# A change to a kernel

A Trainium2 kernel in Tile for eight cores. Each change is traced through the code before it is run; then its result is given, and at the end why.

## The inputs

From the reference program:

~~~python
kernel_name = 'mk_hybrid_d1_jaxref_r4_74d2f4'
~~~

The reference program's inputs, by name, type and shape, before any split over the cores:

~~~text
L0_attn_a_X: bfloat16 [16, 512, 256]
L0_attn_a_Wq: bfloat16 [256, 1024]
L0_attn_a_Wk: bfloat16 [256, 1024]
L0_attn_a_Wv: bfloat16 [256, 1024]
L0_attn_a_Wpost: bfloat16 [1024, 256]
L0_attn_b_wq_w: bfloat16 [256, 256]
L0_attn_b_wq_b: bfloat16 [256]
L0_attn_b_wk_w: bfloat16 [256, 256]
L0_attn_b_wk_b: bfloat16 [256]
L0_attn_b_wv_w: bfloat16 [256, 256]
L0_attn_b_wv_b: bfloat16 [256]
L0_attn_b_wo_w: bfloat16 [256, 256]
L0_attn_b_wo_b: bfloat16 [256]
L0_ffn_W1: bfloat16 [1024, 256]
L0_ffn_b1: bfloat16 [1024]
L0_ffn_W2: bfloat16 [256, 1024]
L0_ffn_b2: bfloat16 [256]
~~~

## The kernel

This version passes the check below. Parts that the changes do not touch are left out, as marked.

~~~python
from contextlib import ExitStack
import ml_dtypes
import numpy as np
import concourse.bass as bass
import concourse.tile as tile
from concourse import mybir
from concourse.kernels.custom_comms.mesh import tile_mesh_allgather_device
F32 = mybir.dt.float32
BF16 = mybir.dt.bfloat16
F16 = mybir.dt.float16
ALU = mybir.AluOpType
ACTF = mybir.ActivationFunctionType
AX = mybir.AxisListType
NB = 2
EPS = 1e-05
def input_shard_spec():
    return {"L0_attn_a_X": (("core_a", "core_b", "hbm"), None, None)}
def _rope_tables():
# ... lines 19 to 23 left out
    sin = np.sin(ang).astype(np.float32)
    cos = np.cos(ang).astype(np.float32)
    tab = np.zeros((128, 4, 32), np.float32)
    for j in range(4):
        rows = np.arange(128) * 4 + j
        tab[:, j, 0:8] = cos[rows]
        tab[:, j, 8:16] = cos[rows]
# ... lines 31 to 37 stand in the diff
        self.tag, self.bufs, self.owner = tag, bufs, owner
        self.users = []
        self.t = None
    def get(self):
        if self.t is None:
            pool, shape, dt, tag, bufs = self.args
            self.t = pool.tile(shape, dt, name=tag, tag=tag, bufs=bufs)
        return self.t
# ... lines 46 to 173 stand in the diff
    rope_d = nc.inline_tensor(_rope_tables(), name="rope_c")
    X = ins["L0_attn_a_X"]
    out = outs[0]
    with ExitStack() as es:
        const = es.enter_context(tc.sbuf_pool(name="const", bufs=1))
        act = es.enter_context(tc.sbuf_pool(name="act", bufs=1))
        work = es.enter_context(tc.sbuf_pool(name="work", bufs=2))
        pss = es.enter_context(tc.psum_pool(name="pss", bufs=2))
        psm = es.enter_context(tc.psum_pool(name="psm", bufs=2))
        pmx = es.enter_context(tc.psum_pool(name="pmx", bufs=2))
        def mm_tile(dt=F32, cols=512, pool=None):
            if pool is pmx:
                return pmx.tile([128, cols], dt, name="mx", tag="mx")
            return psm.tile([128, cols], dt, name="mm", tag="mm")
        xb = []
        for b in range(NB):
            xb.append(act.tile([128, 4, 256], BF16, name=f"xb{b}"))
        eyeb = const.tile([128, 128], BF16, name="eyeb")
# ... lines 192 to 195 left out
        w12 = work.tile([128, 2, 2048], BF16, name="w12", tag="PT", bufs=4)
        b1n = const.tile([8, 128], BF16, name="b1n")
# ... lines 198 to 201 left out
        brow = const.tile([128, 5, 256], BF16, name="brow")
# ... lines 203 to 211 left out
        nc.sync.dma_start(out=xb[1][:], in_=X[1].rearrange("(p j) d -> p j d", j=4))
        nc.sync.dma_start(out=w12[:, 0, :].rearrange("p (k n) -> p k n", k=8), in_=kp("L0_ffn_W1"))
        nc.sync.dma_start(out=w12[:, 1, :].rearrange("p (k n) -> p k n", k=2), in_=kp("L0_ffn_W2"))
        nc.sync.dma_start(out=wpost[:], in_=kp("L0_attn_a_Wpost"))
        nc.sync.dma_start(out=b1n[:], in_=ins["L0_ffn_b1"].rearrange("(k p) -> k p", p=128))
# ... lines 217 to 221 left out
        for i, n in enumerate(("L0_attn_b_wq_b", "L0_attn_b_wk_b", "L0_attn_b_wv_b", "L0_attn_b_wo_b", "L0_ffn_b2")):
            nc.sync.dma_start(out=brow[:, i, :], in_=ins[n][:].partition_broadcast(128))
        eye = const.tile([128, 128], F16, name="eye")
        nc.vector.tensor_copy(eye[:], eyeb[:])
        mhalf = const.tile([128, 4], F32, name="mhalf")
        nc.gpsimd.memset(mhalf[:], -0.5)
        cmean = const.tile([128, 128], F32, name="cmean")
        nc.gpsimd.memset(cmean[:], -1.7 * 0.125 / 128.0 / 2.0 ** 0.5)
        o128 = const.tile([128, 128], BF16, name="o128")
        nc.gpsimd.memset(o128[:], 1.0 / 128.0)
        onesf = const.tile([128, 128], F32, name="onesf")
        nc.gpsimd.memset(onesf[:], 1.0)
        w1T = const.tile([128, 2, 1024], BF16, name="w1T")
# ... lines 235 to 245 stand in the diff
        ld_w12 = S.load(12500.0)
# ... lines 247 to 254 stand in the diff
            return _Tile(pss, [128, 2, 512], F32, "s", 2)
        owner = ["prep"]
        def wt(shape, dt, tag, bufs):
            return _Tile(work, shape, dt, tag, bufs, owner[0])
        def at(shape, dt, tag, bufs):
            return _Tile(act, shape, dt, tag, bufs, owner[0])
        def copy(eng, out_, in_):
            if eng == "ACT":
                nc.scalar.copy(out_, in_)
            else:
# ... lines 265 to 298 stand in the diff
                        srcs = [(f * 128, lambda pq=pq, f=f, hf=hf: pq[:, 1, f * 256 + hf * 128:f * 256 + hf * 128 + 128]) for f in range(8)]
                        dst = w1T[:, hf, :]
# ... lines 301 to 308 stand in the diff
            st = wt([128, 4, 6], F32, "bnst", 3)
            mv = wt([128, 4, 2], F32, "bnmv", 3)
            sm = wt([128, 3, 4], F32, "lnsm", 3)
            so = []
            for j in range(nj):
# ... lines 314 to 323 stand in the diff
                nc.gpsimd.tensor_scalar(out=sm[:, 2, 0:nj], in0=sm[:, 0, 0:nj], scalar1=-1.0, scalar2=None, op0=ALU.mult)
            pool_ok = not first
            no = op({"POOL": 380.0}, nmf, [ro], [mv, sm], bias=bias) if pool_ok else ro
            xo = []
            for j in range(nj):
                def fn(e, j=j):
                    if e == "POOL":
# ... lines 331 to 337 stand in the diff
            pt = mm(F16, 1024)
            srcs = [(k * 512 + j * 128, lambda j=j, k=k: xn[:, j0 + j, k * 128:(k + 1) * 128]) for j in range(nj) for k in range(2)]
            tp = transposes(pt, srcs, eye[:], xo, [pt, xn, xnT], bias=bias)
            def ev(e):
                copy(e, xnT[:, :, j0 * 128:(j0 + nj) * 128], pt[:].rearrange("p (k n) -> p k n", k=2)[:, :, 0:nj * 128])
            eo = op({"DVE": 70.0 + 133.0 * nj, "ACT": 60.0 + 213.0 * nj}, ev, [tp], [pt, xnT], bias=bias)
            return xo, eo
        state = [dict() for _ in range(NB)]
        def new_xn(b):
            return at([128, 4, 256], F16, f"xn{b}", 1), at([128, 2, 512], F16, f"xnT{b}", 1)
        def safe_scores(qkt, PT, h, i):
            ps = psm.tile([128, 512], F32, name="mm", tag="mm", bufs=4)
            nc.tensor.matmul(out=ps[:], lhsT=qkt[64 * h:64 * h + 64, 0, i * 128:(i + 1) * 128], rhs=qkt[64 * h:64 * h + 64, 1, :], start=True, stop=True)
            cm = work.tile([128, 2], F32, name="cm", tag="cm", bufs=3)
            nc.vector.tensor_reduce(out=cm[:, 0:1], in_=ps[:], axis=AX.X, op=ALU.max)
            nc.vector.tensor_scalar(out=cm[:, 1:2], in0=cm[:, 0:1], scalar1=-0.125, scalar2=None, op0=ALU.mult)
            pn = work.tile([128, 512], BF16, name="rt", tag="rt", bufs=2)
            nc.scalar.activation(out=pn[:], in_=ps[:], func=ACTF.Exp, bias=cm[:, 1:2], scale=0.125)
            pt = psm.tile([128, 512], BF16, name="mm", tag="mm", bufs=4)
            for j in range(4):
                nc.tensor.transpose(out=pt[:, j * 128:(j + 1) * 128], in_=pn[:, j * 128:(j + 1) * 128], identity=eyeb[:])
            nc.vector.tensor_copy(PT[:, :, h, i * 128:(i + 1) * 128], pt[:].rearrange("p (j n) -> p j n", j=4))
        def attn_a(b, safe=False):
# ... lines 361 to 365 left out
            xpo = op({"POOL": 2100.0}, lambda e: nc.gpsimd.tensor_tensor(out=xp[:].rearrange("p a b -> p (a b)"), in0=xb[b][:].rearrange("p a b -> p (a b)"), in1=xn[:].rearrange("p a b -> p (a b)"), op=ALU.add), xo, [xp, xn], bias=bias)
# ... lines 367 to 379 left out
            for p in range(8):
                bp = pri("a", b, p)
                qkt = wt([128, 2, 512], F16, "QK", 3)
                eo = []
                for wi, w in enumerate((wq, wk)):
                    ps = mm()
                    def pj(e, ps=ps, w=w, p=p):
                        for k in range(2):
                            nc.tensor.matmul(out=ps[:], lhsT=w[:, k, p * 128:(p + 1) * 128], rhs=xnT[:, k, :], start=(k == 0), stop=(k == 1))
                    po = op({"PE": _pe(2, 512)}, pj, [xT, ld_w0 if p < 2 else ld_wr], [ps, xnT, qkt], mode="F", bias=bp)
                    eo.append(op(EV512, lambda e, ps=ps, qkt=qkt, wi=wi: copy(e, qkt[:, wi, :], ps[:]), [po], [ps, qkt], bias=bp))
                PT = wt([128, 4, 2, 512], BF16, "PT", 4)
                xo_ = []
                if safe:
                    for h in range(2):
                        for i in range(4):
                            xo_.append(op({"DVE": 0.0}, lambda e, h=h, i=i, qkt=qkt, PT=PT: safe_scores(qkt, PT, h, i), eo, [qkt, PT]))
                else:
                    ps = mm()
                    cm = wt([128, 2], F32, "cm", 3)
                    o1 = op({"PE": 60.0}, lambda e, ps=ps, qkt=qkt: nc.tensor.matmul(out=ps[:, 0:64], lhsT=qkt[:, 0, 0:128], rhs=qkt[:, 1, 0:64], start=True, stop=True), eo, [ps, qkt, cm], mode="F", bias=bp)
                    o2 = op({"DVE": 135.0}, lambda e, ps=ps, cm=cm: nc.vector.tensor_reduce(out=cm[:, 0:1], in_=ps[:, 0:64], axis=AX.X, op=ALU.max), [o1], [ps, cm], bias=bp)
                    o3 = op({"PE": 60.0}, lambda e, ps=ps, cm=cm: nc.tensor.matmul(out=ps[:, 64:65], lhsT=cmean[:], rhs=cm[:, 0:1], start=True, stop=True), [o2], [ps, cm], mode="F", bias=bp)
                    o4 = op({"DVE": 70.0}, lambda e, ps=ps, cm=cm: nc.vector.tensor_copy(cm[:, 1:2], ps[:, 64:65]), [o3], [ps, cm], bias=bp)
                    for j in range(4):
                        ps = ss()
# ... lines 406 to 413 stand in the diff
                    def avf(e, av=av, PT=PT, h=h, hh=hh):
                        v = av[:, 0:260].rearrange("p (i e) -> p i e", e=65)
                        for i in range(4):
                            for j in range(4):
                                nc.tensor.matmul(out=v[:, i, :], lhsT=PT[:, j, h, i * 128:(i + 1) * 128], rhs=V[:, j, hh, :], start=(j == 0), stop=(j == 3))
                    ao = op({"PE": _pe(16, 65)}, avf, xo_ + [vo[j, hh // 8] for j in range(4)] + [vm], [av, PT, V, A], mode="F", bias=bp)
                    def nrm(e, av=av, hh=hh):
                        v = av[:, 0:260].rearrange("p (i e) -> p i e", e=65)
# ... lines 422 to 428 stand in the diff
            ho = []
            for f in range(8):
                ps = mm()
                def h1(e, ps=ps, f=f):
                    for k in range(2):
                        nc.tensor.matmul(out=ps[:, 0:n], lhsT=w1T[:, k, f * 128:(f + 1) * 128], rhs=xnT[:, k, i0 * 128:i0 * 128 + n], start=(k == 0), stop=(k == 1))
                po = op({"PE": _pe(2, n)}, h1, [xTo] + prep, [ps, xnT, hT], mode="F", bias=bias)
                def rl(e, ps=ps, f=f):
                    if e == "ACT":
                        nc.scalar.activation(out=hT[:, f, 0:n], in_=ps[:, 0:n], func=ACTF.Relu, bias=b1c[:, f:f + 1])
                    else:
                        nc.vector.tensor_scalar(out=hT[:, f, 0:n], in0=ps[:, 0:n], scalar1=b1c[:, f:f + 1], scalar2=0.0, op0=ALU.add, op1=ALU.max)
                ho.append(op({"DVE": 66.0 + n * 1.042, "ACT": 145.0 + n * 0.834}, rl, [po], [ps, hT], bias=bias))
            outs_ = []
            for i in range(ni):
                ps = mm()
                def h2(e, ps=ps, i=i):
                    for f in range(8):
                        nc.tensor.matmul(out=ps[:, 0:256], lhsT=hT[:, f, i * 128:(i + 1) * 128], rhs=w2T[:, f, :], start=(f == 0), stop=(f == 7))
                po = op({"PE": _pe(8, 256)}, h2, ho, [ps, hT, res], mode="F", bias=bias)
                tl = [ps, xr] + ([res] if res is not xr else [])
                outs_.append(op({"DVE": 335.0}, lambda e, ps=ps, i=i: nc.vector.tensor_tensor(out=res[:, i0 + i, :], in0=ps[:, 0:256], in1=xr[:, i0 + i, :], op=ALU.add), [po, xro[i]], tl, bias=bias))
            return outs_
        def bias_add(b, x, xdeps, row, xr, j0, nj, bias):
            return [op({"POOL": 700.0}, lambda e, j=j: nc.gpsimd.tensor_tensor(out=xr[:, j, :], in0=x[:, j, :], in1=brow[:, row, :], op=ALU.add), xdeps[j - j0] + [ld_b], [x, xr], bias=bias) for j in range(j0, j0 + nj)]
        def mid(b):
# ... lines 455 to 457 left out
            AT = at([128, 8, 512], F16, "AT", 2)
# ... lines 459 to 471 left out
                x1.append(op({"DVE": 335.0}, lambda e, ps=ps, i=i, x=x: nc.vector.tensor_tensor(out=x[:, i, :], in0=ps[:, 0:256], in1=x[:, i, :], op=ALU.add), [po, st["xpo"]], [ps, x], bias=bias))
# ... lines 473 to 485 left out
            V = at([128, 4, 16, 17], F16, f"Vb{b}", 1)
            def ms(e):
                nc.gpsimd.memset(qk[:, :, :, 16:32], 0.0)
                nc.gpsimd.memset(qk[:, :, 16:32, 16:17], -1.0)
                nc.gpsimd.memset(V[:, :, :, 16:17], 1.0)
            mo = op({"POOL": 2200.0}, ms, list(go), [qk, V], bias=bias)
            st["qk"], st["V"], st["vo"] = qk, V, []
            ko = []
            for j in range(4):
                ps = mm()
                t12 = wt([128, 2, 32, 16], F32, "rt", 2)
                def pj(e, ps=ps, j=j):
                    for k in range(2):
                        nc.tensor.matmul(out=ps[:], lhsT=xnT[:, k, j * 128:(j + 1) * 128], rhs=wqk_b[:, k, :], start=(k == 0), stop=False)
                    nc.tensor.matmul(out=ps[:], lhsT=o128[:], rhs=brow[:, 0:2, :].rearrange("p a b -> p (a b)"), start=False, stop=True)
                po = op({"PE": _pe(3, 512)}, pj, [xT, ld_b], [ps, xnT, t12], mode="F", bias=bias)
                def rp(e, ps=ps, t12=t12, j=j):
                    pv = ps[:].rearrange("p (h e) -> p h e", e=16)
                    nc.vector.tensor_tensor(out=t12[:, 0], in0=pv, in1=rope[:, j, 0:16].unsqueeze(1).to_broadcast([128, 32, 16]), op=ALU.mult)
                    nc.vector.tensor_tensor(out=t12[:, 1, :, 0:8], in0=pv[:, :, 8:16], in1=rope[:, j, 16:24].unsqueeze(1).to_broadcast([128, 32, 8]), op=ALU.mult)
                    nc.vector.tensor_tensor(out=t12[:, 1, :, 8:16], in0=pv[:, :, 0:8], in1=rope[:, j, 24:32].unsqueeze(1).to_broadcast([128, 32, 8]), op=ALU.mult)
                ro = op({"DVE": 1270.0}, rp, [po], [ps, t12], bias=bias)
                ko.append(op({"POOL": 1100.0}, lambda e, t12=t12, j=j: nc.gpsimd.tensor_tensor(out=qk[:, j, :, 0:16], in0=t12[:, 0], in1=t12[:, 1], op=ALU.add), [ro, mo], [t12, qk], bias=bias))
                p2 = mm()
# ... lines 510 to 517 stand in the diff
            for base, t, lst in ((16, KT, st["KTo"]), (0, QT, st["QTo"])):
                for g2 in range(2):
                    pt = mm(F16, 1024)
                    srcs = [(q * 512 + j * 128, lambda j=j, base=base, g=2 * g2 + q: qk[:, j, base + 4 * g:base + 4 * g + 4, :].rearrange("p a b -> p (a b)")) for q in range(2) for j in range(4)]
                    tp = transposes(pt, srcs, eye[:], ko, [pt, qk, t], bias=bias)
                    lst.append(op(EV1024H, lambda e, pt=pt, t=t, g2=g2: copy(e, t[:, 2 * g2:2 * g2 + 2, :].rearrange("p a b -> p (a b)"), pt[:]), [tp], [pt, t], bias=bias))
        def attn_b(b, i0):
            st = state[b]
            qk, QT, KT, V = st["qk"], st["QT"], st["KT"], st["V"]
            if "QT2" not in st:
                st["QT2"] = at([128, 4, 512], F16, "QTb", 3)
                st["y"] = at([128, 4, 256], F16, f"yb{b}", 1)
            QT2, y = st["QT2"], st["y"]
            yo = []
            for g in range(4):
# ... lines 533 to 544 stand in the diff
                tp = transposes(pt, srcs, eye[:], mo, [pt, qk, QT2], bias=bias)
                q2 = op({"DVE": 200.0, "ACT": 270.0}, lambda e, pt=pt, g=g: copy(e, QT2[:, g, i0 * 128:(i0 + 2) * 128], pt[:]), [tp], [pt, QT2], bias=bias)
                PT = wt([128, 2, 2, 4, 256], BF16, "PT", 4)
                eo = []
                for j2 in range(2):
                    for h2 in range(2):
                        ps = ss()
                        def sc(e, ps=ps, g=g, j2=j2, h2=h2):
                            for jj in range(2):
                                for h in range(2):
# ... lines 555 to 561 stand in the diff
                def avf(e, av=av, PT=PT, g=g):
                    v = av[:, 0:136].rearrange("p (i h e) -> p i h e", i=2, h=4)
                    for h in range(4):
                        for i in range(2):
                            for j in range(4):
                                nc.tensor.matmul(out=v[:, i, h, :], lhsT=PT[:, h // 2, h % 2, j, i * 128:(i + 1) * 128], rhs=V[:, j, 4 * g + h, :], start=(j == 0), stop=(j == 3))
                ao = op({"PE": _pe(32, 17)}, avf, eo + st["vo"], [av, PT, V, rec, y], mode="F", bias=bias)
                def nrm(e, av=av, rec=rec, g=g):
# ... lines 570 to 576 stand in the diff
            bias = pri("post", b, i0)
            ni = 2
            st = state[b]
            x, y = st["x"], st["y"]
            yT = wt([128, 2, 256], F16, "yT", 2)
            pt = mm(F16, 1024)
            srcs = [(k * 256 + i * 128, lambda i=i, k=k: y[:, i0 + i, k * 128:(k + 1) * 128]) for i in range(ni) for k in range(2)]
            tp = transposes(pt, srcs, eye[:], st["yo", i0], [pt, y, yT], bias=bias)
            to = op({"DVE": 340.0, "ACT": 490.0}, lambda e: copy(e, yT[:], pt[:, 0:512].rearrange("p (k n) -> p k n", k=2)), [tp], [pt, yT], bias=bias)
            if "xr2" not in st:
                st["xr2"] = at([128, 4, 256], F32, f"xr{b}", 2)
                st["xn2"] = new_xn(b)
                st["res"] = at([128, 4, 256], BF16, f"xout{b}", 1)
            xr, res = st["xr2"], st["res"]
            xn, xnT = st["xn2"]
            x3 = []
            for i in range(ni):
                ps = mm()
                def wo(e, ps=ps, i=i):
                    for k in range(2):
                        nc.tensor.matmul(out=ps[:, 0:256], lhsT=yT[:, k, i * 128:(i + 1) * 128], rhs=wo_b[:, k, :], start=(k == 0), stop=(k == 1))
                po = op({"PE": _pe(2, 256)}, wo, [to, ld_b], [ps, yT], mode="F", bias=bias)
                x3.append(op({"DVE": 335.0}, lambda e, ps=ps, i=i: nc.vector.tensor_tensor(out=x[:, i0 + i, :], in0=ps[:, 0:256], in1=x[:, i0 + i, :], op=ALU.add), [po, st["xo"][i0 + i]], [ps, x], bias=bias))
            _, xT = layernorm(b, x, [[o] for o in x3], xn, xnT, i0, ni, bias)
            xro = bias_add(b, x, [[o] for o in x3], 4, xr, i0, ni, bias)
            fo = ffn_core(b, xnT, xT, xr, xro, res, i0, ni, bias)
            def fin(e):
# ... lines 604 to 610 stand in the diff
            alls = const.tile([128, 8, 2], BF16, name="alls")
            r = recA[:].rearrange("p a b c -> p (a b c)")
            def own(e):
                nc.vector.tensor_reduce(out=lim[:, 0:1], in_=r, axis=AX.X, op=ALU.max)
# ... lines 615 to 630 stand in the diff
                owner[0] = b
                attn_a(b, safe)
                mid(b)
                for i0 in (0, 2):
                    attn_b(b, i0)
# ... lines 636 to 648 stand in the diff
            for o in cur[0].ops:
                o.fn(next(iter(o.alts)))
~~~

## The check

Each version is built for the chip and then run in the instruction-level simulator with its race detector on. The run must end, and the outputs must be finite and agree with the reference within bounds. A version can fail by a data race, a semaphore race, a deadlock, NaN or inf, wrong values, a read of memory that it has not written, or a refusal by the build. The simulator fills memory that was never written with NaN and refuses most reads of bytes that still belong to an earlier tile. Tile gives a tile its slot at its first write; tiles of one tag take their slots in the order in which the code first writes them, while other ready work may be reordered; a deadlock over slots is found when the kernel is built. The race detector takes semaphore waits and drains, with what follows from them, as order. Queue order serves between TensorE's matmuls and transposes, except in the row-tile case below; on another engine it does not order a compute instruction's write after an earlier compute instruction's read, whatever the distance. It also counts as data races, when nothing orders them, two engines on one PSUM bank and 32-partition quadrant, reads included; two matmuls from different row tiles of one tiling mode into one bank and quadrant; and two Pool instructions in which different Q7 cores both read or both write the same 16 partitions, the cores being counted from each operand's start partition. A wait on an engine's compute instruction covers its earlier compute instructions. Most reads of SBUF or PSUM bytes last written under another tensor's name are refused, padding included.

## Change 1, to the kernel above

~~~diff
--- before.py
+++ after.py
@@ -31,7 +31,6 @@
         tab[:, j, 16:24] = -sin[rows]
         tab[:, j, 24:32] = sin[rows]
     return 0.5 * tab.reshape(128, 128)
-LAT = {"PE": 230.0, "DVE": 150.0, "ACT": 170.0, "POOL": 150.0, "SP": 2000.0, "LOAD": 0.0}
 class _Tile:
     def __init__(self, pool, shape, dt, tag, bufs, owner=None):
         self.args = (pool, shape, dt, tag, bufs)
@@ -46,128 +45,70 @@
     def __getitem__(self, k):
         return self.get()[k]
 class _Op:
-    __slots__ = ("fn", "alts", "deps", "tiles", "mode", "caps", "bias", "succ", "cp", "n", "end", "eng", "start", "left", "ready")
-    def __init__(self, fn, alts, deps, tiles, mode, caps, bias):
-        self.fn, self.alts, self.tiles, self.mode, self.caps, self.bias = fn, alts, tiles, mode, caps, bias
-        self.deps = [d for d in deps if d is not None]
-        self.succ = []
-        self.cp = 0.0
-        self.end = None
-class _Sched:
+    def __init__(self, fn, alts):
+        self.fn, self.alts = fn, alts
+class _Program:
     def __init__(self):
         self.ops = []
-        self.caps = {}
-    def op(self, alts, fn, deps=(), tiles=(), mode=None, caps=(), bias=0.0):
-        o = _Op(fn, alts, deps, list(tiles), mode, list(caps), bias)
-        o.n = len(self.ops)
-        for d in o.deps:
-            d.succ.append(o)
-        for t in o.tiles:
-            t.users.append(o)
+    def op(self, alts, fn, *_, **__):
+        o = _Op(fn, alts)
         self.ops.append(o)
         return o
     def load(self, at):
-        o = self.op({"LOAD": 0.0}, None)
-        o.end, o.eng, o.start = at, "LOAD", at
-        return o
-    def schedule(self):
-        for o in reversed(self.ops):
-            d = min(o.alts.values())
-            o.cp = d + max((s.cp + LAT[min(o.alts, key=o.alts.get)] for s in o.succ), default=0.0)
-        free, last_mode = {}, None
-        slots = {}
-        for o in self.ops:
-            for t in o.tiles:
-                slots[t.tag] = t.bufs
-            o.left = sum(1 for d in o.deps if d.end is None)
-            o.ready = max((d.end + LAT[d.eng] for d in o.deps if d.end is not None), default=0.0)
-        slot_free = {k: [0.0] * v for k, v in slots.items()}
-        held, pending, queue = set(), {}, {}
-        for o in self.ops:
-            for t in o.tiles:
-                if id(t) not in pending and t.owner is not None:
-                    queue.setdefault((t.tag, t.owner), []).append(t)
-                pending[id(t)] = len(t.users)
-        for o in self.ops:
-            for t in o.tiles:
-                if t.t is not None and id(t) not in held:
-                    held.add(id(t))
-                    queue[t.tag, t.owner].remove(t)
-                    slot_free[t.tag].pop()
-        tile_end = {}
-        cap_use = {}
-        avail = [o for o in self.ops if o.end is None and o.left == 0]
-        order = []
-        while avail:
-            best = None
-            for o in avail:
-                ts = o.ready
-                ok = True
-                for t in o.tiles:
-                    if id(t) not in held:
-                        sf = slot_free[t.tag]
-                        if not sf or (t.owner is not None and queue[t.tag, t.owner][0] is not t):
-                            ok = False
-                            break
-                        ts = max(ts, min(sf))
-                if not ok:
-                    continue
-                for c, lim in o.caps:
-                    u = cap_use.setdefault(c, [])
-                    if len(u) >= lim:
-                        ts = max(ts, sorted(u)[-lim])
-                for e, d in o.alts.items():
-                    st = max(ts, free.get(e, 0.0))
-                    key = (st + (PRI['DVEpen'] if e == 'DVE' and len(o.alts) > 1 else 0.0), -(o.cp + o.bias), d)
-                    if best is None or key < best[0]:
-                        best = (key, o, e, d)
-            if best is None:
-                for o in avail:
-                    print(o.n, o.fn.__qualname__, [(t.tag, t.owner, id(t) in held, len(slot_free[t.tag])) for t in o.tiles])
-                raise RuntimeError("no group can be scheduled")
-            (st, _, _), o, e, d = best
-            if e == "PE" and o.mode != last_mode:
-                d += 120.0
-                last_mode = o.mode
-            o.start, o.end, o.eng = st, st + d, e
-            free[e] = o.end
-            order.append(o)
-            avail.remove(o)
-            for t in o.tiles:
-                if id(t) not in held:
-                    held.add(id(t))
-                    if t.owner is not None:
-                        queue[t.tag, t.owner].pop(0)
-                    sf = slot_free[t.tag]
-                    sf.remove(min(sf))
-                tile_end[id(t)] = max(tile_end.get(id(t), 0.0), o.end + LAT[e])
-                pending[id(t)] -= 1
-                if pending[id(t)] == 0:
-                    slot_free[t.tag].append(tile_end[id(t)])
-            for c, lim in o.caps:
-                cap_use[c].append(o.end)
-            for s in o.succ:
-                s.left -= 1
-                s.ready = max(s.ready, o.end + LAT[e])
-                if s.left == 0:
-                    avail.append(s)
-        left = [o for o in self.ops if o.end is None]
-        assert not left, f"{len(left)} groups were not scheduled"
-        order.sort(key=lambda o: (o.start, o.n))
-        self.order = order
-        return max(o.end for o in order)
-    def emit(self):
-        for o in self.order:
-            o.fn(o.eng)
+        return None
+    def emit(self, order):
+        engines = {e[0]: e for e in ("PE", "DVE", "ACT", "SP")}
+        for t in order.split():
+            o = self.ops[int(t[:-1])]
+            e = engines.get(t[-1], "POOL")
+            if t[-1] == "P":
+                e = "PE" if "PE" in o.alts else "POOL"
+            o.fn(e)
 REC_MAX = 1e30
 REC_MIN = 1e-33
-PRI = {
-    "chk": -50000.0, "bmx": 3, "DVEpen": 0.0, "PEN": 0.0,
-    "a0": (100000.0, 3600.0), "v0": (100000.0, 1000.0), "mid0": (100000.0, 0.0), "gelu0": (200000.0, 0.0), "ffn0": (100000.0, 0.0), "proj0": (100000.0, 0.0), "max0": (100000.0, 1000.0), "exp0": (100000.0, 1000.0), "post0": (100000.0, 0.0),
-    "a1": (0.0, 3600.0), "v1": (0.0, 1000.0), "mid1": (0.0, 0.0), "gelu1": (100000.0, 0.0), "ffn1": (0.0, 0.0), "proj1": (0.0, 0.0), "max1": (0.0, 1000.0), "exp1": (0.0, 1000.0), "post1": (0.0, 0.0),
-}
+ORDER = """
+32P 588P 21D 22D 23D 20D 24P 26D 27D 25D 28D 31P 29P 30D 576D 49P 577D 51P 50D 69P 52D 71P 70D 53P 63P 72A 54D 57P 579D 55P 73P 41P 578D 2A 56D 91P
+74D 580P 42D 75P 35P 92D 33P 76D 36D 64A 45P 34D 37P 46D 58A 61P 38D 89P 62A 582D 59P 90D 39P 60A 581D 81P 40D 93P 111P 82A 94D 583D 65P 112D 3A 67P
+66D 83P 68D 103P 584D 95P 109P 96D 84A 587P 43P 110D 47P 104A 44D 101P 48D 113P 102A 0P 114D 99P 1D 115P 4P 585P 116D 100A 5D 6D 79P 14D 80A 77P 13D
+131P 78A 7D 121P 129P 132D 122A 85P 15D 87P 130A 586A 86D 97P 119P 88D 133P 98A 149P 134D 8D 151P 120A 105P 150D 123P 152A 117P 106D 124A 107P 171P
+108D 118A 141P 172D 135P 169P 136D 142A 125P 170D 127P 126D 143P 128D 139P 144A 153P 173P 18P 154D 174D 175P 155P 11P 140A 19D 137P 176D 156D 12D 9P
+138A 163P 10D 16P 164A 179P 17D 147P 180A 145P 148D 181P 146D 177P 182A 189P 591P 190D 178A 161P 592D 191P 162A 157P 192D 593P 158A 159P 594D 193P
+589P 160A 194D 183P 590D 195P 184A 167P 196D 165P 168D 197P 166D 199P 198A 185P 187P 200A 186D 201P 188D 595P 202A 203P 596D 601P 204A 603P 602D 597P
+604D 207P 598D 205P 208D 599P 206D 605P 600D 213P 606D 211P 214A 209P 212A 215P 607P 216A 627P 608D 628D 615P 210A 613P 609P 645P 610D 611P 625P 646D
+281P 217P 612D 626D 614A 219P 218D 616A 225D 237P 221P 220D 226D 238P 223P 222D 227D 239P 619P 224D 617P 620A 228D 240P 629P 665P 630D 229P 631P 647P
+618A 666D 635P 632D 648D 667P 636A 230P 623P 233P 234D 231D 668A 232P 621P 624D 235P 622D 633P 236D 659P 634A 649P 669P 253P 650D 670D 251P 254D 651P
+657P 252D 255P 652D 660A 249P 256D 241P 250D 658A 243P 242D 247P 244D 245P 248A 671P 639P 246D 655P 640A 672D 263P 656A 257P 264D 268D 280P 259P 258D
+265D 277P 261P 260D 266D 278P 653P 262D 637P 654A 267D 279P 685P 687P 269P 686D 638A 663P 688D 661P 270P 664D 643P 274P 272D 273D 271P 677P 662D 673P
+678A 644D 275P 641P 276D 674A 675P 642D 282P 676A 287P 283D 295P 300P 296D 699P 284P 301D 285P 288D 290P 679P 292P 680A 291D 289P 286D 705P 293D 683P
+706A 297P 684D 294P 681P 298D 693P 689P 725P 682D 299P 707P 726A 690D 691P 727P 708D 306P 692D 728D 700A 308P 307D 304P 694A 309D 302P 305D 709P 729P
+303A 697P 710D 730D 695P 711P 731P 745P 698A 712D 732D 343P 746D 696A 747P 344D 713P 345D 748A 319P 714A 739P 321D 310P 320D 740A 703P 311D 701P 312D
+733P 704D 340P 734A 702D 735P 342D 749P 736A 719P 341D 388P 750D 720A 737P 390D 751P 389D 738A 391P 752D 715P 393D 449P 716A 392D 741P 451D 743P 450D
+759P 744D 452P 760A 742D 717P 454D 718A 313P 453D 757P 315D 758A 521P 314D 723P 522D 721P 523D 755P 722D 316P 756A 724D 753P 318D 754A 358P 317D 359D
+364P 360D 322P 365D 323A 761P 366D 367P 324P 762D 330P 325A 369D 763P 368D 331A 337P 328P 764D 329A 339D 771P 338D 767P 772A 1132D 769P 1133S 765P
+768A 326P 766A 361P 362D 363D 770A 334P 370P 336D 327A 779P 837P 335D 371A 773P 780D 784D 796P 777P 774D 781D 793P 775P 778D 783D 795P 385P 776D 346P
+794P 386D 332P 347A 387D 476P 352P 782D 350P 478D 353A 785P 477D 382P 351A 376P 333D 786P 384D 524P 377A 788P 372P 383D 787P 373A 525D 473P 354P 789P
+526D 790P 355A 394P 348P 475D 791P 395D 349A 474D 467P 378P 792D 400P 379A 468D 443P 469D 401A 805P 444D 799P 806A 445D 803P 800A 1134D 518P 396P 804D
+797P 397A 519D 809P 520D 798A 801P 810D 515P 402P 802D 807P 517D 403A 811P 516D 808A 356P 812D 500P 357D 815P 502D 501D 446P 816D 819P 822D 834P 447D
+813P 448D 820D 824D 836P 497P 374P 814D 455P 499D 375A 817P 833P 821D 456A 498D 494P 457P 818D 459P 491P 823D 835P 458A 496D 825P 460A 398P 495D 527P
+493D 399A 380P 826P 492D 827P 528A 461P 830D 463P 828P 829D 470P 462A 381D 831P 471D 464A 404P 832D 472D 846P 838P 847D 405D 843P 839D 841P 851P 844D
+840P 856P 842D 845P 848P 852D 857D 406P 849D 853P 407A 410P 854D 408P 850P 479P 480A 481P 409D 483P 855P 411D 503P 412D 484A 465P 413D 420P 482A 862P
+504D 466D 414P 860P 863D 864P 421P 861D 858P 415P 865D 416P 485P 507P 859D 417P 1135P 486A 1136D 875P 920P 508A 876D 505P 921D 506A 418P 877D 487P
+419A 922D 893P 529P 488A 899P 894D 530A 900D 434P 901D 511P 435A 509P 895D 512A 869P 430P 870D 432P 510A 533P 871D 422P 431A 433D 426P 534A 423D 917P
+427D 424P 918D 428P 425A 531P 919D 429A 866P 535P 532A 896P 867D 536A 897D 436P 898D 489P 437A 868D 890P 490D 440P 892D 891D 872P 441D 902P 873D 438P
+903A 874D 999P 439D 878P 442S 1001D 513P 879A 1000D 914P 886P 514D 884P 916D 887A 947P 948D 537P 885A 915D 880P 949D 923P 908P 538D 881A 924D 944P
+909A 925D 910P 945D 539P 911A 882P 946D 938P 540D 883A 926P 939D 906P 927A 940D 941P 904P 907A 1029P 943D 905A 928P 1030D 888P 942D 929A 1031D 912P
+889D 1005P 930P 913D 934P 1007D 1053P 931A 1054D 950P 935A 932P 1006D 541P 951D 933A 1055D 543P 956P 544D 1080P 542D 952P 554P 957A 1081D 1002P 553P
+1082D 953A 936P 1003D 1004D 958P 1023P 954P 937D 959A 1025D 1032P 1024D 955A 1034D 1008P 1033D 960P 1009D 1010D 1026P 961D 1011P 1027D 962P 1012A
+1028D 963A 1056P 1013P 546D 1019P 1047P 1014A 1057D 1058D 1020A 966P 1048D 1015P 1049D 964P 1016A 1035P 1017P 965D 967D 1036A 976P 1050P 968D 1018A
+1077P 1039P 1052D 977P 1040A 1079D 1041P 1021P 1078D 1042A 1051D 1074P 1037P 969D 1059P 1076D 1038A 970P 1043P 1060D 1075D 1044A 1071P 1063P 971P
+1022D 972P 973D 1064A 1045P 1072D 1073D 974P 1067P 1061P 975D 1046D 1083P 1062A 992P 1084D 986P 993D 988P 987D 990P 1068A 984P 989D 982P 991D 980P
+985D 983A 978P 981D 1065P 1087P 979D 545D 1066A 994P 547P 1088A 996P 548P 995D 549D 550P 1085P 1091P 997D 1069P 998S 1086A 551P 1092A 1070D 1089P 552D
+1090A 561P 555P 562D 563P 556D 1093P 564D 559P 1094D 557P 560A 569P 558D 1095P 570D 565P 567P 1096D 566A 568D 1097P 1099P 1098D 573P 1100D 1109P 1101D
+1102D 1110P 571P 574D 1103P 572D 1104P 575S 1105D 1106P 1107P 1108D 1117P 1121P 1118D 1123P 1122D 1115P 1125P 1124D 1116A 1119P 1126D 1113P 1120D
+1111P 1114D 1112A 1127P 1129P 1128D 1130D 1131S
+"""
 def _pe(n, cols):
-    return n * max(26.0, cols / 1.95 + 2.5)
+    return 1.07 * n * max(26.0, cols / 1.95 + 2.5)
 def kernel(tc: tile.TileContext, ins: dict, outs: list) -> None:
     nc = tc.nc
     eye_d = nc.inline_tensor(np.eye(128, dtype=np.float32).astype(ml_dtypes.bfloat16), name="eye_c")
@@ -235,11 +176,11 @@
         w2T = const.tile([128, 8, 256], BF16, name="w2T")
         b1c = const.tile([128, 8], F32, name="b1c")
         recA = act.tile([128, NB, 16, 4], F32, name="recA")
-        S = _Sched()
+        S = _Program()
         cur = [S]
         def op(*args, **kw):
             return cur[0].op(*args, **kw)
-        ld_x = [S.load(3400.0), S.load(9000.0)]
+        ld_x = [S.load(2300.0), S.load(8000.0)]
         ld_w0 = S.load(4500.0)
         ld_wv = S.load(5500.0)
         ld_wr = S.load(7500.0)
@@ -247,8 +188,7 @@
         ld_post = S.load(14000.0)
         ld_b = S.load(22000.0)
         def pri(stage, b, k=0.0):
-            base, step = PRI[stage + str(b)]
-            return base - step * k
+            return (stage + str(b), k)
         def mm(dt=F32, cols=512):
             return _Tile(psm, [128, cols], dt, "mm", 4)
         def ss():
@@ -265,34 +205,34 @@
                 nc.vector.tensor_copy(out_, in_)
         EV512 = {"DVE": 600.0, "ACT": 480.0}
         EV1024H = {"DVE": 600.0, "ACT": 905.0}
-        def transposes(dst, srcs, ident, deps, tiles, bias=0.0):
+        def transposes(dst, srcs, ident, deps, tiles, bias=None):
             def fn(e):
                 for col, mk in srcs:
                     nc.tensor.transpose(out=dst[:, col:col + 128], in_=mk(), identity=ident)
             return op({"PE": _pe(len(srcs), 128)}, fn, deps, tiles, mode="F", bias=bias)
-        def prep_ffn():
+        def prep_ffn(bias=("prep", 0.0)):
             pb = mm(BF16, 8)
-            o1 = op({"PE": 60.0}, lambda e: nc.tensor.transpose(out=pb[:, :], in_=b1n[:, :], identity=eyeb[0:8, 0:8]), [ld_post], [pb], mode="X")
-            o2 = op({"DVE": 70.0}, lambda e: nc.vector.tensor_copy(b1c[:], pb[:, :]), [o1], [pb])
+            o1 = op({"PE": 60.0}, lambda e: nc.tensor.transpose(out=pb[:, :], in_=b1n[:, :], identity=eyeb[0:8, 0:8]), [ld_post], [pb], mode="X", bias=("prep", 0.0))
+            o2 = op({"DVE": 70.0}, lambda e: nc.vector.tensor_copy(b1c[:], pb[:, :]), [o1], [pb], bias=bias)
             st = const.tile([128, 2], F32, name="wabs")
             junk = at([128, 2, 2048], BF16, "AT", 2)
             wtile = _Tile(work, [128, 2, 2048], BF16, "PT", 4, "prep")
             wtile.t = w12
-            oa = [op({"ACT": 1900.0}, lambda e, w=w: nc.scalar.activation(out=junk[:, w, :], in_=w12[:, w, :], func=ACTF.Abs, accum_out=st[:, w:w + 1]), [ld_w12], [junk, wtile]) for w in range(2)]
+            oa = [op({"ACT": 1900.0}, lambda e, w=w: nc.scalar.activation(out=junk[:, w, :], in_=w12[:, w, :], func=ACTF.Abs, accum_out=st[:, w:w + 1]), [ld_w12], [junk, wtile], bias=bias) for w in range(2)]
             pg = mm(F32, 2)
-            om = op({"PE": 110.0}, lambda e: nc.tensor.matmul(out=pg[:, :], lhsT=onesf[:], rhs=st[:], start=True, stop=True), oa, [pg], mode="F")
+            om = op({"PE": 110.0}, lambda e: nc.tensor.matmul(out=pg[:, :], lhsT=onesf[:], rhs=st[:], start=True, stop=True), oa, [pg], mode="F", bias=bias)
             th = const.tile([128, 4], F32, name="th")
             n = 1.0 / (1024 * 256)
             def thf(e):
                 nc.vector.tensor_scalar(out=th[:, 0:2], in0=pg[:, :], scalar1=0.5 * n, scalar2=0.5 * EPS, op0=ALU.mult, op1=ALU.add)
                 nc.vector.tensor_scalar(out=th[:, 2:4], in0=pg[:, :], scalar1=-0.5 * n, scalar2=-0.5 * EPS, op0=ALU.mult, op1=ALU.add)
-            ot = op({"DVE": 150.0}, thf, [om], [pg])
+            ot = op({"DVE": 150.0}, thf, [om], [pg], bias=bias)
             done = []
             for wi in range(2):
                 pq = at([128, 2, 2048], BF16, "AT", 2)
-                q1 = op({"DVE": 663.0}, lambda e, pq=pq, wi=wi: nc.vector.tensor_scalar(out=pq[:, 0, :], in0=w12[:, wi, :], scalar1=th[:, wi:wi + 1], scalar2=None, op0=ALU.is_gt), [ot], [pq, wtile])
-                q2 = op({"DVE": 663.0}, lambda e, pq=pq, wi=wi: nc.vector.tensor_scalar(out=pq[:, 1, :], in0=w12[:, wi, :], scalar1=th[:, 2 + wi:3 + wi], scalar2=None, op0=ALU.is_lt), [ot], [pq, wtile])
-                q3 = op({"DVE": 1140.0}, lambda e, pq=pq: nc.vector.tensor_tensor(out=pq[:, 1, :], in0=pq[:, 0, :], in1=pq[:, 1, :], op=ALU.subtract), [q1, q2], [pq])
+                q1 = op({"DVE": 663.0}, lambda e, pq=pq, wi=wi: nc.vector.tensor_scalar(out=pq[:, 0, :], in0=w12[:, wi, :], scalar1=th[:, wi:wi + 1], scalar2=None, op0=ALU.is_gt), [ot], [pq, wtile], bias=bias)
+                q2 = op({"DVE": 663.0}, lambda e, pq=pq, wi=wi: nc.vector.tensor_scalar(out=pq[:, 1, :], in0=w12[:, wi, :], scalar1=th[:, 2 + wi:3 + wi], scalar2=None, op0=ALU.is_lt), [ot], [pq, wtile], bias=bias)
+                q3 = op({"DVE": 1140.0}, lambda e, pq=pq: nc.vector.tensor_tensor(out=pq[:, 1, :], in0=pq[:, 0, :], in1=pq[:, 1, :], op=ALU.subtract), [q1, q2], [pq], bias=bias)
                 for hf in range(2):
                     pt = mm(BF16, 1024)
                     if wi == 0:
@@ -301,8 +241,8 @@
                     else:
                         srcs = [((f4 * 2 + dk) * 128, lambda pq=pq, f=hf * 4 + f4, dk=dk: pq[:, 1, dk * 1024 + f * 128:dk * 1024 + f * 128 + 128]) for f4 in range(4) for dk in range(2)]
                         dst = w2T[:, hf * 4:hf * 4 + 4, :].rearrange("p f d -> p (f d)")
-                    tp = transposes(pt, srcs, eyeb[:], [q3], [pt, pq])
-                    done.append(op(EV1024H, lambda e, pt=pt, dst=dst: copy(e, dst, pt[:]), [tp], [pt]))
+                    tp = transposes(pt, srcs, eyeb[:], [q3], [pt, pq], bias=bias)
+                    done.append(op(EV1024H, lambda e, pt=pt, dst=dst: copy(e, dst, pt[:]), [tp], [pt], bias=bias))
             return [o2] + done
         prep = prep_ffn()
         def layernorm(b, x, xdeps, xn, xnT, j0, nj, bias, first=False):
@@ -314,10 +254,9 @@
                 def fn(e, j=j):
                     nc.vector.bn_stats(out=st[:, j, :], in_=x[:, j0 + j, :])
                     nc.vector.bn_aggr(out=mv[:, j, :], in_=st[:, j, :])
-                so.append(op({"DVE": 410.0}, fn, xdeps[j], [st, mv] + ([x] if isinstance(x, _Tile) else []), bias=bias))
+                so.append(op({"DVE": 490.0}, fn, xdeps[j], [st, mv] + ([x] if isinstance(x, _Tile) else []), bias=bias))
             def rsq(e):
-                nc.gpsimd.tensor_scalar(out=sm[:, 0, 0:nj], in0=mv[:, 0:nj, 1], scalar1=EPS, scalar2=None, op0=ALU.add)
-                nc.gpsimd.tensor_tensor(out=sm[:, 1, 0:nj], in0=sm[:, 0, 0:nj], in1=mhalf[:, 0:nj], op=ALU.pow)
+                nc.gpsimd.tensor_scalar(out=sm[:, 1, 0:nj], in0=mv[:, 0:nj, 1], scalar1=EPS, scalar2=-0.5, op0=ALU.add, op1=ALU.pow)
             ro = op({"POOL": 190.0 + 330.0 + 165.0 * nj}, rsq, so, [mv, sm], bias=bias)
             def nmf(e):
                 nc.gpsimd.tensor_tensor(out=sm[:, 0, 0:nj], in0=mv[:, 0:nj, 0], in1=sm[:, 1, 0:nj], op=ALU.mult)
@@ -331,7 +270,7 @@
                         nc.gpsimd.tensor_scalar(out=xn[:, j0 + j, :], in0=x[:, j0 + j, :], scalar1=sm[:, 1, j:j + 1], scalar2=sm[:, 2, j:j + 1], op0=ALU.mult, op1=ALU.add)
                     else:
                         nc.vector.tensor_scalar(out=xn[:, j0 + j, :], in0=x[:, j0 + j, :], scalar1=mv[:, j, 0:1], scalar2=sm[:, 1, j:j + 1], op0=ALU.subtract, op1=ALU.mult)
-                al = {"DVE": 260.0}
+                al = {"DVE": 320.0}
                 if pool_ok:
                     al["POOL"] = 480.0
                 xo.append(op(al, fn, [no], [mv, sm, xn] + ([x] if isinstance(x, _Tile) else []), bias=bias))
@@ -406,8 +345,8 @@
                         def sc(e, ps=ps, qkt=qkt, j=j):
                             for h in range(2):
                                 nc.tensor.matmul(out=ps[:, h, :], lhsT=qkt[64 * h:64 * h + 64, 1, j * 128:(j + 1) * 128], rhs=qkt[64 * h:64 * h + 64, 0, :], start=True, stop=True)
-                        so = op({"PE": 270.0}, sc, eo, [ps, qkt, PT], mode="R", bias=bp + 3000.0)
-                        xo_.append(op({"ACT": 1000.0}, lambda e, ps=ps, PT=PT, cm=cm, j=j: nc.scalar.activation(out=PT[:, j, :, :], in_=ps[:], func=ACTF.Exp, bias=cm[:, 1:2], scale=0.125), [so, o4], [ps, PT, cm], bias=bp + 3000.0))
+                        so = op({"PE": 270.0}, sc, eo, [ps, qkt, PT], mode="R", bias=bp)
+                        xo_.append(op({"ACT": 1000.0}, lambda e, ps=ps, PT=PT, cm=cm, j=j: nc.scalar.activation(out=PT[:, j, :, :], in_=ps[:], func=ACTF.Exp, bias=cm[:, 1:2], scale=0.125), [so, o4], [ps, PT, cm], bias=bp))
                 for h in range(2):
                     hh = 2 * p + h
                     av = mm(F32, 512)
@@ -422,7 +361,7 @@
                         rec = recA[:, b, hh, :]
                         nc.vector.reciprocal(out=rec, in_=v[:, :, 64])
                         nc.vector.tensor_tensor(out=A[:, :, hh * 64:hh * 64 + 64], in0=v[:, :, 0:64], in1=rec.unsqueeze(2).to_broadcast([128, 4, 64]), op=ALU.mult)
-                    st["Ao"][hh] = op({"DVE": 450.0}, nrm, [ao], [av, A], bias=bp)
+                    st["Ao"][hh] = op({"DVE": 540.0}, nrm, [ao], [av, A], bias=bp)
         def ffn_core(b, xnT, xTo, xr, xro, res, i0, ni, bias):
             n = ni * 128
             hT = at([128, 8, 512], F16, "AT", 2)
@@ -510,8 +449,8 @@
                 def pv2(e, p2=p2, j=j):
                     for k in range(2):
                         nc.tensor.matmul(out=p2[:, 0:256], lhsT=xnT[:, k, j * 128:(j + 1) * 128], rhs=wv_b[:, k, :], start=(k == 0), stop=(k == 1))
-                vp = op({"PE": _pe(2, 256)}, pv2, [xT, ld_b], [p2, xnT, V], mode="F", bias=bias - 5000.0)
-                st["vo"].append(op({"DVE": 335.0}, lambda e, p2=p2, j=j: nc.vector.tensor_tensor(out=V[:, j, :, 0:16], in0=p2[:, 0:256].rearrange("p (h e) -> p h e", e=16), in1=brow[:, 2, :].rearrange("p (h e) -> p h e", e=16), op=ALU.add), [vp, mo], [p2, V], bias=bias - 5000.0))
+                vp = op({"PE": _pe(2, 256)}, pv2, [xT, ld_b], [p2, xnT, V], mode="F", bias=(bias[0], bias[1] + 1.0))
+                st["vo"].append(op({"DVE": 335.0}, lambda e, p2=p2, j=j: nc.vector.tensor_tensor(out=V[:, j, :, 0:16], in0=p2[:, 0:256].rearrange("p (h e) -> p h e", e=16), in1=brow[:, 2, :].rearrange("p (h e) -> p h e", e=16), op=ALU.add), [vp, mo], [p2, V], bias=(bias[0], bias[1] + 1.0)))
             QT = at([128, 4, 512], F16, "QTb", 3)
             KT = at([128, 4, 512], F16, "KTb", 2)
             st["QT"], st["KT"], st["QTo"], st["KTo"] = QT, KT, [], []
@@ -533,12 +472,16 @@
                 bias = pri("max", b, 2.0 * i0 + g)
                 mo = []
                 for i in (i0, i0 + 1):
-                    for h in range(4):
-                        ps = mm()
-                        r, hh = 32 * h, 4 * g + h
-                        po = op({"PE": 200.0}, lambda e, ps=ps, r=r, g=g, i=i: nc.tensor.matmul(out=ps[:], lhsT=QT[r:r + 32, g, i * 128:(i + 1) * 128], rhs=KT[r:r + 32, g, :], start=True, stop=True, tile_position=(r, 0)),
-                                st["QTo"] + st["KTo"], [ps, QT, KT], mode="Q", caps=[("bmx", PRI["bmx"])], bias=bias)
-                        mo.append(op({"DVE": 600.0}, lambda e, ps=ps, hh=hh, i=i: nc.vector.tensor_reduce(out=qk[:, i, hh, 16:17], in_=ps[:], axis=AX.X, op=ALU.max), [po], [ps, qk], bias=bias))
+                    for h2 in range(2):
+                        pp = [mm(), mm()]
+                        def bm(e, pp=pp, g=g, i=i, h2=h2):
+                            for h in range(2):
+                                r = 32 * (2 * h2 + h)
+                                nc.tensor.matmul(out=pp[h][:], lhsT=QT[r:r + 32, g, i * 128:(i + 1) * 128], rhs=KT[r:r + 32, g, :], start=True, stop=True, tile_position=(r, 0))
+                        po = op({"PE": 400.0}, bm, st["QTo"] + st["KTo"], pp + [QT, KT], mode=f"Q{3 << (2 * h2)}", bias=bias)
+                        for h in range(2):
+                            hh = 4 * g + 2 * h2 + h
+                            mo.append(op({"DVE": 600.0}, lambda e, ps=pp[h], hh=hh, i=i: nc.vector.tensor_reduce(out=qk[:, i, hh:hh + 1, 16], in_=ps[:], axis=AX.X, op=ALU.max), [po], [pp[h], qk], bias=bias))
                 bias = pri("exp", b, 2.0 * i0 + g)
                 pt = mm(F16, 256)
                 srcs = [(i * 128, lambda g=g, i=i: qk[:, i0 + i, 4 * g:4 * g + 4, :].rearrange("p a b -> p (a b)")) for i in range(2)]
@@ -555,7 +498,7 @@
                                     r = 32 * (2 * h2 + h)
                                     j = 2 * j2 + jj
                                     nc.tensor.matmul(out=ps[:, h, jj * 256:(jj + 1) * 256], lhsT=KT[r:r + 32, g, j * 128:(j + 1) * 128], rhs=QT2[r:r + 32, g, i0 * 128:i0 * 128 + 256], start=True, stop=True, tile_position=(r, 0))
-                        so = op({"PE": 280.0}, sc, [q2] + st["KTo"], [ps, QT2, KT, PT], mode="Q", bias=bias)
+                        so = op({"PE": 440.0}, sc, [q2] + st["KTo"], [ps, QT2, KT, PT], mode=f"Q{3 << (2 * h2)}", bias=bias)
                         eo.append(op({"ACT": 905.0}, lambda e, ps=ps, PT=PT, j2=j2, h2=h2: nc.scalar.activation(out=PT[:, h2, :, 2 * j2:2 * j2 + 2, :].rearrange("p h j n -> p h (j n)"), in_=ps[:], func=ACTF.Exp), [so], [ps, PT], bias=bias))
                 av = mm()
                 rec = wt([128, 2, 4], F32, "recb", 2)
@@ -570,7 +513,7 @@
                     v = av[:, 0:136].rearrange("p (i h e) -> p i h e", i=2, h=4)
                     nc.vector.reciprocal(out=rec[:], in_=v[:, :, :, 16])
                     nc.vector.tensor_tensor(out=y[:, i0:i0 + 2, g * 64:(g + 1) * 64].rearrange("p i (h e) -> p i h e", e=16), in0=v[:, :, :, 0:16], in1=rec[:].unsqueeze(3).to_broadcast([128, 2, 4, 16]), op=ALU.mult)
-                yo.append(op({"DVE": 280.0}, nrm, [ao], [av, rec, y], bias=bias))
+                yo.append(op({"DVE": 400.0}, nrm, [ao], [av, rec, y], bias=bias))
             st["yo", i0] = yo
         ov = out.rearrange("(r b) (p j) d -> b p r j d", b=NB, j=4)
         def post(b, i0):
@@ -604,7 +547,7 @@
                 every = act.tile([128, 8, 256 * ni], BF16, name=f"every{b}{i0}", tag="every", bufs=1)
                 tile_mesh_allgather_device(tc, every[:], res[:, i0:i0 + ni, :].rearrange("p a b -> p (a b)"), "R p f -> S p R f", replica_groups=[list(range(8))])
                 nc.sync.dma_start(out=ov[b][:, :, i0:i0 + ni, :], in_=every[:].rearrange("p r (j d) -> p r j d", j=ni))
-            op({"SP": 1000.0}, fin, fo, [res], bias=bias)
+            op({"SP": 9500.0}, fin, fo, [res], bias=bias)
         def check_shift(deps):
             lim = const.tile([128, 4], F32, name="lim")
             okb = const.tile([128, 2], BF16, name="okb")
@@ -615,16 +558,16 @@
                 nc.vector.tensor_reduce(out=lim[:, 1:2], in_=r, axis=AX.X, op=ALU.min)
                 nc.vector.tensor_scalar(out=okb[:, 0:1], in0=lim[:, 0:1], scalar1=REC_MAX, scalar2=None, op0=ALU.is_lt)
                 nc.vector.tensor_scalar(out=okb[:, 1:2], in0=lim[:, 1:2], scalar1=REC_MIN, scalar2=None, op0=ALU.is_gt)
-            o = op({"DVE": 550.0}, own, deps, bias=PRI["chk"])
+            o = op({"DVE": 550.0}, own, deps, bias=("chk", 0.0))
             def send(e):
                 tile_mesh_allgather_device(tc, alls[:], okb[:], "R p f -> S p R f", replica_groups=[list(range(8))])
-            o = op({"SP": 12000.0}, send, [o], bias=PRI["chk"])
+            o = op({"SP": 12000.0}, send, [o], bias=("chk", 0.0))
             def count(e):
                 nc.vector.tensor_reduce(out=lim[:, 2:3], in_=alls[:].rearrange("p r f -> p (r f)"), axis=AX.X, op=ALU.add)
-            o = op({"DVE": 90.0}, count, [o], bias=PRI["chk"])
+            o = op({"DVE": 90.0}, count, [o], bias=("chk", 0.0))
             ps = mm()
-            o = op({"PE": 60.0}, lambda e: nc.tensor.matmul(out=ps[:, 0:1], lhsT=onesf[:], rhs=lim[:, 2:3], start=True, stop=True), [o], [ps], mode="F", bias=PRI["chk"])
-            op({"DVE": 70.0}, lambda e: nc.vector.tensor_scalar(out=flag[:], in0=ps[0:1, 0:1], scalar1=16 * 128 - 0.5, scalar2=None, op0=ALU.is_lt), [o], [ps], bias=PRI["chk"])
+            o = op({"PE": 60.0}, lambda e: nc.tensor.matmul(out=ps[:, 0:1], lhsT=onesf[:], rhs=lim[:, 2:3], start=True, stop=True), [o], [ps], mode="F", bias=("chk", 0.0))
+            op({"DVE": 70.0}, lambda e: nc.vector.tensor_scalar(out=flag[:], in0=ps[0:1, 0:1], scalar1=16 * 128 - 0.5, scalar2=None, op0=ALU.is_lt), [o], [ps], bias=("chk", 0.0))
         flag = const.tile([1, 1], mybir.dt.int32, name="flag")
         def forward(safe):
             for b in range(NB):
@@ -636,13 +579,11 @@
                     post(b, i0)
         forward(False)
         check_shift([o for b in range(NB) for o in state[b]["Ao"].values()])
-        total = S.schedule()
-        print("model", total)
         with tc.manual_schedule(engines={mybir.EngineType.PE, mybir.EngineType.Activation, mybir.EngineType.DVE}):
-            S.emit()
+            S.emit(ORDER)
         bad = nc.values_load(flag[0:1, 0:1], min_val=0, max_val=1)
         with tc.If(bad != 0):
-            cur[0] = _Sched()
+            cur[0] = _Program()
             for b in range(NB):
                 state[b] = {}
             forward(True)
~~~

### Trace

1. Hunks, in order.
 - `LAT` goes; `_Sched` becomes `_Program`. `op` only records `fn` and `alts`, `load` records nothing and returns None, and `emit(ORDER)` runs ops by index with an engine letter.
 - `PRI` goes and `ORDER` comes in. `_pe`, the load times and several cost numbers change.
 - `pri` returns a tuple, and `bias` arguments are added in `prep_ffn`.
 - `rsq` becomes one Pool `tensor_scalar` (add, pow) writing `sm[:, 1]`; `mhalf` loses its reader.
 - `bias=bp`, `(bias[0], bias[1] + 1.0)` and `("chk", 0.0)` replace arithmetic on numbers.
 - The block maximum in `attn_b` groups two heads: `pp = [mm(), mm()]`, two matmuls in one op, two reduces into `qk[:, i, hh:hh + 1, 16]`.
 - The end calls `S.emit(ORDER)` and creates `_Program()` for the safe branch.

2. Numbering. Does the table count ops as the code does? Loads append nothing, so `prep_ffn` starts at 0: o1, o2, two Abs (2, 3), om 4, ot 5, then 7 ops per `wi`, giving 0..19. Batch 0 starts at 20: four stats 20-23, ro 24, four xn 25-28, transpose 29, eviction 30, xpo 31, V memset 32, sixteen V ops 33-48. Eight `p` trips of 20 ops fill 49-208. The table's `32P 588P 21D 22D 23D 20D 24P 26D` fits. Batch 1 starts at 576, so a batch is 556 ops, and 20 + 2*556 = 1132 leaves exactly the five check ops 1132D, 1133S, 1134D, 1135P, 1136D.

3. `attn_b` numbering under the grouped maximum. Per `g`: 4 groups of 3 = 12, transpose and copy 2, scores and Exp 8, ao and nrm 2, so 24. 310 + 4*24 = 406, where `post` begins with 406P 407A. `post` takes 37 ops: yT 2, wo 4, norm 8, bias_add 2, ffn 20, fin 1, ending at 442S. The next `attn_b` is 443-538 and its `post` 539-575, with 575S last. The count closes on 576.

4. Engine letters. `engines` maps D, A, S to names; for "P", `"PE" if "PE" in o.alts else "POOL"`. xn op 416P has alts DVE and POOL, so it becomes POOL; 29P becomes PE. Both are intended.

5. Nothing checks dependences any more, so does some consumer come before its producer? In that case Tile would order the read ahead of the write.
 - Prep: 0P, 1D; 2A, 3A, 4P, 5D, then 6D, 14D, 13D, 7D, 15D, 8D. 18P is after 15D, 9P and 11P after 8D, and the copies 19D, 12D, 10D, 17D follow their transposes.
 - p=0: 49P 51P 50D 52D, 53P 54D 55P 56D, 63P 57P, 64A and 58A after 56D, then 61P 62A 59P 60A and 65P after them. The V copies 34D, 38D, 42D, 46D also precede 65P.
 - Middle: ko ops 284, 289, 294, 299 come before 306P, 308P, 304P, 302P. The copies 307D, 309D, 305D, 303A precede 319P's successor reads only if 319P is later; it is.
 - g=0: 310, 313, 316, 319 with reduces 311-321 precede 322P, 323A, then 324-331, 332P, 333D.
 - 406P comes after 333D, 357D, 381D and 405D; 442S after 441D and 439D.
 - Last: 1022D, 1046D, 1070D, 1094D precede 1095P, and 1131S follows 1128D and 1130D.
 Every dependence sampled is in order.

6. 281P, the memset of `qk` and `V`, is emitted before 217P. Its dependence `go` comes from lines left out. Batch 1 has the same placement (837P before 773P). The memset precedes the writes 284P and 286D, which the printed lines need.

7. `check_shift`: does 1132D read `recA` before all of it is written? Batch 1's last nrm ops are 762D and 764D. The table has `762D ... 764D ... 772A 1132D`; closed.

8. Tag slots, where the order could deadlock.
 - "s", 2 slots: 63P, 57P held; 64A frees one and 58A the other before 61P, and 62A precedes 60A's group. No third is held.
 - "QK", 3: p=3's first copy 110D comes after p=0's last score 59P; p=4's 132D after 77P; p=5's 150D after 97P; p=6's 170D after 117P. These are tight but each closes.
 - "cm", 3: p=3's 114D is after 60A; p=4's 134D after 78A.
 - "PT", 4, with `w12` in one: p=3's first write 122A follows 7D, the last read of `w12`.
 - "QTb", 3: QT b0, QT2 b0, QT b1, then QT2 b1 at 879A. The last read of QT b0 is 470P, which is earlier.

9. "mm", 4, with pairs taken at once. Trace from 343P: 2 held, 747P makes 3; 344D, 345D, 748A bring 0. 319P 2, 321D 1, 310P 3, 320D 2, 703P 3, 311D 2, 701P 3, 312D 2, 704D 1, 340P 3, 702D 2, 342D 1, 749P 2, 341D 1, 388P 3. It stays at or below 4, so no cycle arises in that stretch.

10. Row tiles. `pp[0]` and `pp[1]` are separate `psm` tiles, each padded to one bank, and the matmuls at r and r+32 go one to each. The Trainium skill's page on PSUM forbids two row tiles into one bank and quadrant; here the banks differ. A later row tile in the same bank waits for the `tensor_reduce` that reads it. The scores op still puts h=0 and h=1 in separate 2 KiB halves of `ps`. The output slice `[:, i, hh:hh + 1, 16]` is [128, 1], the same element as before.

11. `rsq`: all fp32 in SBUF, so Pool may take it. Pow ran on Pool before as a tensor op; two immediates in `tensor_scalar` is the form that xn already uses with two scalars. (var+eps)^-0.5 is unchanged. `sm[:, 0]` is written by `nmf` before `nmf` reads it, and the first layer norm reads only `sm[:, 1]`. Every operand covers all 128 partitions, so each Q7 core stays on its own sixteen. `mhalf` is written and never read, which harms nothing.

12. Names. Do tuples meet arithmetic? The printed uses of `bias + number` and `PRI` are all converted; `[ld_b]` holds None and is ignored by `*_`. `t.users` is not touched. In the safe branch `_Program` has `ops`, and no load with `fn` None is among them; before, `op` likewise gave only forward ops there.

13. The two-batch gathers are emitted 1133S, 442S, 998S, 575S, 1131S on every core alike, each with its input complete. `every` has one slot, and Tile waits for the store before the next gather writes it.

14. Weighing. No fault was found. The riskiest item is the hand-fixed order, where one tight point is the QK slot reuse at 150D after 97P; the table places them so. What remains is an unsampled token out of place or an unseen line using `bias` as a number. The forecast is a pass.

Verdict before the run: it passes the check (chance of passing: 87 in 100).

### Result

The version was refused by the build.

~~~text
AssertionError: tensor_scalar on nc.gpsimd: op0=add and op1=pow must each be one of bypass, add, subtract, mult, max, min, is_equal, is_gt, is_ge, is_le, is_lt, the Pool engine's TENSOR_SCALAR op set (neuron-cc: NCC_IXCG966 "Instruction engine check failed (Pool)"; a bit-vector op pair is a Vector-engine-only form there, NCC_IBIR766). not_equal and the bit-vector ops run on nc.vector.tensor_scalar; divide, pow, mod and abs_max on neither engine's tensor_scalar
~~~

## Trying a fix

The message refuses a `tensor_scalar` on `nc.gpsimd` with op0=add and op1=pow, since pow is not in the Pool engine's TENSOR_SCALAR set; it adds that pow runs on neither engine's `tensor_scalar`. The only printed instruction with that pair is the new line of `rsq`, which fuses the add of `EPS` and the power -0.5. Before the change the power was a `tensor_tensor` on Pool against `mhalf[:, 0:nj]`, a form that passed the build. Step 11 took the two-scalar form of xn as a precedent, but xn uses mult and add, both in the set. A repair has to raise to -0.5 without `tensor_scalar`. Moving the line to `nc.vector` would be refused too, so the two former lines return; `mhalf` is still allocated and filled with -0.5. No other printed `tensor_scalar` uses pow, divide, mod or abs_max.

~~~diff
--- before.py
+++ after.py
@@ -257,5 +257,6 @@
                 so.append(op({"DVE": 490.0}, fn, xdeps[j], [st, mv] + ([x] if isinstance(x, _Tile) else []), bias=bias))
             def rsq(e):
-                nc.gpsimd.tensor_scalar(out=sm[:, 1, 0:nj], in0=mv[:, 0:nj, 1], scalar1=EPS, scalar2=-0.5, op0=ALU.add, op1=ALU.pow)
+                nc.gpsimd.tensor_scalar(out=sm[:, 0, 0:nj], in0=mv[:, 0:nj, 1], scalar1=EPS, scalar2=None, op0=ALU.add)
+                nc.gpsimd.tensor_tensor(out=sm[:, 1, 0:nj], in0=sm[:, 0, 0:nj], in1=mhalf[:, 0:nj], op=ALU.pow)
             ro = op({"POOL": 190.0 + 330.0 + 165.0 * nj}, rsq, so, [mv, sm], bias=bias)
             def nmf(e):
~~~

The add and the `tensor_tensor` power are the pair that the passing kernel used, and both stay inside the same op, so the indices in `ORDER` do not move. `sm[:, 0]` is rewritten by `nmf` only after the power has read it, as before. The remaining risk is what the build refusal hid: a slot deadlock or a misplaced token in the fixed order, or the paired row-tile matmuls. The sampled counts and dependences hold, so a pass is likely. Chance of passing: 86 in 100.

The patched version passed the check.

The run confirms that Pool's `tensor_tensor` takes the power and that the rest of the change, with its fixed `ORDER` and paired maxima, passes together; it was not run on a chip. The patch cures the fault. It gives up one hunk of the change, the fused `rsq`, so `mhalf` has a reader again. No hunk was tested alone.

## Why change 1 failed

The rule comes from the message: each op of a Pool `tensor_scalar` has to be in that instruction's own set. The test is made at build time, when `S.emit(ORDER)` first reaches an `rsq` op at `24P`, so no schedule or value matters. Before the change the exponent came from a tile, and the power went through `tensor_tensor`, which that set does not govern.

On a chip. The build refuses this version, so no program exists and nothing reaches a chip.

The trace in hindsight. Step 11 went wrong. It said "Pow ran on Pool before as a tensor op; two immediates in `tensor_scalar` is the form that xn already uses with two scalars" and took `pow` as legal on that ground. Legality in `tensor_tensor` was carried over to another instruction without a check. The removed lines gave a hint: a constant exponent was kept as a `mhalf` tile and a second Pool instruction was spent on it, which a legal `op1=ALU.pow` would have made needless.

Smaller slips. Step 9 began its count with "343P: 2 held"; the tile of 745P is also open there, so three are held until 746D, and two only after it. Step 8 named some first writes wrongly. In the table 112D comes before 110D and 172D before 170D, so they are the first QK copies of `p` = 3 and `p` = 6, and batch 1's QT2 is first written at 903A, before 879A. Each of these still follows the last read that step 8 names for its slot. The patched version passed with the same table, so neither slip hid a fault that the check finds.

To carry over. When a change folds two instructions into one by moving an op such as `pow` into `tensor_scalar`, check that op against the op set of that instruction on that engine. Its acceptance in `tensor_tensor` on the same engine does not carry over.
